# Conditioned transformer layers and graph attention over 32 sequences of 32 tokens

A Trainium2 kernel in raw Bass, and a series of changes to it. Each change is traced through the code, then its result is given.

The kernel holds 32 sequences of 32 tokens as eight 128-row tiles, split into two chunks of four tiles each. Every compute engine walks `schedule()`, which runs each stage of `ORDER` for chunk 0 and then for chunk 1. The Tensor engine forms products and transposes in four PSUM banks per chunk, the Vector engine does normalisation, softmax maxima and residuals, and the Scalar engine does exponentials, Gelu and most copies out of PSUM. The Pool engine takes inverse roots into `rstd[c]`, spreads half of the value blocks into `vb`, and adds attention outputs into `y[0][c]`. Only hand-written semaphores order the engines, most of them one per chunk and counted up from stage to stage.

## The inputs

The reference program's inputs, by name, type and shape:

~~~text
x: float32 [32, 32, 128]
cond_1024: float32 [32, 128]
mask_BxSxSx11_ik0: int32 [32, 32, 32, 11]
L1_cond_Wc: float32 [128, 768]
L1_cond_bc: float32 [768]
L1_cond_Wq: float32 [128, 128]
L1_cond_bq: float32 [128]
L1_cond_Wk: float32 [128, 128]
L1_cond_bk: float32 [128]
L1_cond_Wv: float32 [128, 128]
L1_cond_bv: float32 [128]
L1_cond_Wo: float32 [128, 128]
L1_cond_bo: float32 [128]
L1_cond_W1: float32 [128, 512]
L1_cond_b1: float32 [512]
L1_cond_W2: float32 [512, 128]
L1_cond_b2: float32 [128]
L2_cond_W_self: float32 [128, 256]
L2_cond_b_self: float32 [128]
L2_cond_w_bias: float32 [11]
L2_cond_b_bias: float32 []
L2_cond_Wq: float32 [2, 128, 128]
L2_cond_bq: float32 [2, 128]
L2_cond_Wk: float32 [2, 128, 128]
L2_cond_bk: float32 [2, 128]
L2_cond_Wout: float32 [2, 16, 8, 128]
L2_cond_bout: float32 [2, 128]
L3_cond_norm1_w: float32 [128]
L3_cond_film1_w: float32 [128, 256]
L3_cond_film1_b: float32 [256]
L3_cond_q_w: float32 [128, 128]
L3_cond_q_b: float32 [128]
L3_cond_k_w: float32 [128, 128]
L3_cond_k_b: float32 [128]
L3_cond_v_w: float32 [128, 128]
L3_cond_v_b: float32 [128]
L3_cond_proj_w: float32 [128, 128]
L3_cond_proj_b: float32 [128]
L3_cond_norm2_w: float32 [128]
L3_cond_film2_w: float32 [128, 256]
L3_cond_film2_b: float32 [256]
L3_cond_mlp_w1: float32 [128, 512]
L3_cond_mlp_b1: float32 [512]
L3_cond_mlp_w2: float32 [512, 128]
L3_cond_mlp_b2: float32 [128]
~~~

## The kernel

This version passes the check below. Parts that the changes do not touch are left out, as marked.

~~~python
from contextlib import ExitStack
import numpy as np
import concourse.bass as bass
from concourse import mybir
F32 = mybir.dt.float32
I32 = mybir.dt.int32
BF16 = mybir.dt.bfloat16
ALU = mybir.AluOpType
ACT = mybir.ActivationFunctionType
AX = mybir.AxisListType
B, S, D = 32, 32, 128
P = 128
BT = P // S
NT = B // BT
NC = 2
T = NT // NC
CB = T * BT
CW = T * P
NH, DH = 16, 8
J, R = 4, 4
MLP = 4
NONGT = 20
NL = 11
VW = R * DH + R
NEG = -9000000000000000.0
LN_EPS, RMS_EPS = 1e-5, 1e-6
LN_MIN = 2.0 ** -64
LOG_TINY, LOG_HUGE = -103.97, 88.8
KEEP = 0.9
PARTS = 3
TOPK = D // 2
ORDER = ("stats0", "apply0", "mod0", "qkv0", "soft0", "turn0", "values0", "yt0", "wo0", "res0",
# ... lines 33 to 37 left out
def schedule():
    return [(name, c) for name in ORDER for c in range(NC)]
COLS = {}
# ... lines 41 to 44 left out
NCOL = sum(n for _, n in COLS.values())
def _places(parts):
    at, out = 0, {}
    for name, n in parts:
        out[name] = at
        at += n
    return out, at
# ... lines 52 to 55 left out
CAT, CN = _places((("ident", P), ("sel", NT * B), ("rmask", R)))
def build(nc, x, cond, condT, adj, cols, w1, w2, w3, consts, selT_d, rows, wb, out):
    ctx = ExitStack()
    with ctx:
        def sb(name, shape, dt=F32):
            return ctx.enter_context(nc.sbuf_tensor(name, shape, dt))
        def sem(name):
            return ctx.enter_context(nc.semaphore(name))
        def sems(name):
            return [sem(f"{name}{c}") for c in range(NC)]
        def per_chunk(name, shape, dt=F32):
            return [sb(f"{name}{c}", shape, dt) for c in range(NC)]
        bank = [[ctx.enter_context(nc.psum_tensor(f"bank{c}_{i}", [P, CW], F32)) for i in range(4)]
# ... lines 69 to 134 left out
        yT = [xn[c][:, :, :].rearrange("p t d -> p (t d)") for c in range(NC)]
        wlab = [kx[0][c][:, :, :, :].rearrange("p b r k -> p (b r k)")[:, 0:T * S * NL]
                .rearrange("p (g l) -> p g l", l=NL) for c in range(NC)]
        hid = [pr[c][:, :, :, :, :].rearrange("p i t r k -> p i (t r k)") for c in range(NC)]
        zsel = per_chunk("zsel", [PARTS * B, CW], BF16)
        edgeb = per_chunk("edgeb", [P, 2, T, S])
        s3 = per_chunk("s3", [P, T, S])
        mx3 = per_chunk("mx3", [P, T])
        sm3 = per_chunk("sm3", [P, T])
        p3 = per_chunk("p3", [P, T, BT, S])
        v3 = vS[0]
        ld_x = sems("ld_x")
        ld_cond, ld_const, ld_selT, ld_cols, ld_w1, ld_w2, ld_w3, ld_adj = (sem(n) for n in (
            "ld_cond", "ld_const", "ld_selT", "ld_cols", "ld_w1", "ld_w2", "ld_w3", "ld_adj"))
        (const_set, score_mm, score_in, clip_set, ln_done, keys_done, l0_chain, mask_done, negexp,
         silu_chain, silu_done, mods_mm, mods_done, pool_chain, l3w_mm, l3w_done,
         qself_mm, qself_done, bqs_done, films_mm, bias_done, part_done) = (sem(n) for n in (
             "const_set", "score_mm", "score_in", "clip_set", "ln_done", "keys_done", "l0_chain",
             "mask_done", "negexp", "silu_chain", "silu_done", "mods_mm", "mods_done", "pool_chain",
             "l3w_mm", "l3w_done", "qself_mm", "qself_done", "bqs_done", "films_mm",
             "bias_done", "part_done"))
        (mask_mm, x_ready, stats, aggr, rstd_done, xn_done, xt_done, mod_half, xm_done, qkv_mm, q_in,
         k_in, v_in, vb_done, vb_pool, b2_added, logits, biased, max_done, sub_done, exp_done, pt_mm, pt_in,
         pv_mm, rs_done, y_done, yt_mm, yt_in, wo_mm, gate_done, gt_mm, up_mm, gelu_done, down_mm,
         x1t_mm, x1t_in, rowsum_mm, z_done, self_mm, self_in, eb_done, ysum, selft_mm, rel_done,
         sc3_mm, mx3_done, sub3, exp3, sum3, nrm3, pt3_done, y3_mm, stored) = (sems(n) for n in (
             "mask_mm", "x_ready", "stats", "aggr", "rstd_done", "xn_done", "xt_done", "mod_half",
             "xm_done", "qkv_mm", "q_in", "k_in", "v_in", "vb_done", "vb_pool", "b2_added", "logits", "biased",
             "max_done", "sub_done", "exp_done", "pt_mm", "pt_in", "pv_mm", "rs_done", "y_done",
             "yt_mm", "yt_in", "wo_mm", "gate_done", "gt_mm", "up_mm", "gelu_done", "down_mm",
             "x1t_mm", "x1t_in", "rowsum_mm", "z_done", "self_mm", "self_in", "eb_done", "ysum",
             "selft_mm", "rel_done", "sc3_mm", "mx3_done", "sub3", "exp3", "sum3", "nrm3",
             "pt3_done", "y3_mm", "stored"))
        def colof(name, i=0):
            at = COLS[name][0] + i
            return col[:, at:at + 1]
        def keys_of(a):
            return S if a == 0 else NONGT
        def buf(a):
            return 0 if a in (0, 1) else 1
        def expand_values(eng, a, c, b4, r):
            src = vS[buf(a)][c][S * b4:S * b4 + S, :, :].rearrange("p t (j d) -> p t j d", j=J)
            return eng.tensor_copy(vb[buf(a)][c][S * r:S * r + S, :, b4, :, DH * r:DH * r + DH],
                                   src[:, :, :, DH * r:DH * r + DH])
        DVE_B4, POOL_B4 = (0, 1), (2, 3)
        CH = range(NC)
        block = ctx.enter_context(nc.Block())
        @block.sync
        def _(sp):
            xv = x.rearrange("(t p) d -> p t d", p=P)
            sp.dma_start(cst[:, :], consts).then_inc(ld_const, 16)
            for c in CH:
                sp.dma_start(xin[c][:, :, :], xv[:, T * c:T * c + T, :]).then_inc(ld_x[c], 16)
            sp.dma_start(selT[:, :], selT_d).then_inc(ld_selT, 16)
            sp.dma_start(w1s[:, :], w1).then_inc(ld_w1, 16)
            sp.dma_start(w3s[:, :], w3).then_inc(ld_w3, 16)
            sp.dma_start(adjs[:, :, :], adj.rearrange("(t p) e -> p t e", p=P)).then_inc(ld_adj, 16)
            sp.dma_start(wbb[:, :], wb.partition_broadcast(P)).then_inc(ld_adj, 16)
            sp.dma_start(rowb[:, :, :].rearrange("p a d -> p (a d)"),
                         rows.partition_broadcast(P)).then_inc(ld_w3, 16)
            sp.dma_start(w2s[:, :], w2).then_inc(ld_w2, 16)
            ov = out.rearrange("(t p) d -> p t d", p=P)
            for c in CH:
                sp.wait_ge(x_ready[c], 6)
                sp.dma_start(ov[:, T * c:T * c + T, :], xres[c][:, :, :]).then_inc(stored[c], 16)
            for c in CH:
                sp.wait_ge(stored[c], 16)
        @block.gpsimd
        def _(pool):
            steps = [0]
            copies = [0] * NC
            def chain(ins):
                steps[0] += 1
                ins.then_inc(pool_chain, 1)
                pool.wait_ge(pool_chain, steps[0])
            for c in CH:
                for a in range(2):
                    chain(pool.memset(vb[a][c][:, :, :, :, :], 0.0))
                    chain(pool.memset(pr2[c][:, :, :, :, NONGT:], 0.0) if a == 0
                          else pool.memset(p3[c][:, :, :, :], 0.0))
                    for r in range(R):
                        chain(pool.memset(vb[a][c][S * r:S * r + S, :, :, :, R * DH + r], 1.0))
            chain(pool.memset(ones96[:, :], 1.0))
            pool.memset(half[:, :], -0.5).then_inc(const_set, 1)
            pool.wait_ge(const_set, 1)
            pool.wait_ge(ld_cols, 16)
            pool.wait_ge(ld_const, 16)
            for a, kb in enumerate((colof("bk1"), colof("bk2", 0), colof("bk2", 1))):
                pool.tensor_scalar(kbias[:, a, :], rmask, kb, None, ALU.mult)
            pool.tensor_scalar(bqs[:, 0:1], colof("bq1"), 1.0 / DH, None, ALU.mult)
            pool.tensor_scalar(bqs[:, 1:2], colof("bq2", 0), DH ** -0.5, None, ALU.mult)
            pool.tensor_scalar(bqs[:, 2:3], colof("bq2", 1), DH ** -0.5, None, ALU.mult)
            pool.tensor_scalar(bqs[:, 3:4], colof("bq3"), D ** -0.5, None, ALU.mult).then_inc(bqs_done, 1)
            def inverse_root(n, c):
                pool.wait_ge(aggr[c], n + 1)
                if n < 2:
                    chain(pool.tensor_scalar(var[c][:, :], mv[c][:, :, 1], LN_EPS, None, ALU.add))
                else:
                    chain(pool.tensor_tensor(var[c][:, :], mv[c][:, :, 0], mv[c][:, :, 0], ALU.mult))
                    chain(pool.tensor_tensor(var[c][:, :], var[c][:, :], mv[c][:, :, 1], ALU.add))
                    chain(pool.tensor_scalar(var[c][:, :], var[c][:, :], RMS_EPS, None, ALU.add))
                pool.tensor_tensor(rstd[c][:, :], var[c][:, :], half[:, :], ALU.pow).then_inc(rstd_done[c], 1)
                pool.wait_ge(rstd_done[c], n + 1)
            pool.wait_ge(ld_w3, 32)
            chain(pool.tensor_tensor(bout[:, :], rowb[:, 0, :], rowb[:, 1, :], ALU.add))
            def stage(name, c):
                if name in ("stats0", "stats1", "stats2", "stats3"):
                    inverse_root(int(name[-1]), c)
                elif name in ("soft0", "soft1", "soft2"):
                    pool.wait_ge(v_in[c], int(name[-1]) + 1)
                    for b4 in POOL_B4:
                        for r in range(R):
                            done = expand_values(pool, int(name[-1]), c, b4, r)
                            done.then_inc(vb_pool[c], 1)
                            copies[c] += 1
                            pool.wait_ge(vb_pool[c], copies[c])
                elif name == "mod3":
                    pool.wait_ge(xn_done[c], 4)
                    pool.tensor_tensor(xres[c][:, :, :], xres[c][:, :, :],
                                       rowb[:, 3, :].unsqueeze(1).to_broadcast([P, T, D]), ALU.add)\
                        .then_inc(b2_added[c], 1)
                elif name == "values1":
                    pool.wait_ge(y_done[c], 4)
                    v0 = y[0][c][:, :, :, :, :].rearrange("p t h j d -> p t (h j d)")
                    bb = bout[:, :].unsqueeze(1).to_broadcast([P, T, D])
                    pool.tensor_tensor(v0, v0, bb, ALU.add).then_inc(ysum[c], 1)
                    pool.wait_ge(ysum[c], 1)
                elif name == "values2":
                    pool.wait_ge(y_done[c], 6)
                    pool.wait_ge(ysum[c], 1)
                    f0 = y[0][c][:, :, :, :, :].rearrange("p t h j d -> p (t h j d)")
                    f1 = y[1][c][:, :, :, :, :].rearrange("p t h j d -> p (t h j d)")
                    pool.tensor_tensor(f0, f0, f1, ALU.add).then_inc(ysum[c], 1)
            for name, c in schedule():
                stage(name, c)
        @block.scalar
        def _(act):
            act.dma_start(condr[:, :], cond).then_inc(ld_cond, 16)
            act.dma_start(condc[:, :], condT).then_inc(ld_cond, 16)
            act.dma_start(col[:, :], cols).then_inc(ld_cols, 16)
            act.wait_ge(clip_set, 1)
            act.activation(lnr[:, :], rclip[:, :], ACT.Ln).then_inc(ln_done, 1)
            act.wait_ge(ld_cond, 32)
            act.activation(expc[:, :], condc[:, :], ACT.Exp, scale=-1.0).then_inc(negexp, 1)
            def evac_qkv(a, c):
                i, n = buf(a), a
                sc = (1.0 / DH, DH ** -0.5, DH ** -0.5, D ** -0.5)[a]
                act.wait_ge(qkv_mm[c], 3 * n + 1)
                act.activation(qT[i][c][:, :], bank[c][1][:, :], ACT.Identity,
                               bias=bqs[:, a:a + 1], scale=sc).then_inc(q_in[c], 1)
                act.wait_ge(qkv_mm[c], 3 * n + 2)
                if a == 3:
                    act.activation(kT[c][:, :], bank[c][2][:, :], ACT.Identity, bias=colof("bk3"))\
# ... lines 288 to 295 left out
            def exponentials(a, c):
                w, kn = (pr if a == 0 else pr2), keys_of(a)
                for j in range(J):
                    act.wait_ge(sub_done[c], 4 * a + j + 1)
                    v = w[c][:, j, :, :, 0:kn].rearrange("p t r k -> p (t r) k")
                    act.activation(v, v, ACT.Exp).then_inc(exp_done[c], 1)
            def evac_weights(a, c):
                for j in range(J):
                    act.wait_ge(pt_mm[c], 4 * a + j + 1)
                    act.activation(pT[c][:, j, :], bank[c][j][:, :], ACT.Copy).then_inc(pt_in[c], 1)
            def gelus(m, c):
                name = ("b11", "b13")[m]
                for i in range(MLP):
                    act.wait_ge(up_mm[c], MLP * m + i + 1)
                    act.activation(hid[c][:, i, :], bank[c][(i + 1) % 4][:, :], ACT.Gelu,
                                   bias=colof(name, i)).then_inc(gelu_done[c], 1)
            act.wait_ge(bqs_done, 1)
            def stage(name, c):
                if name in ("qkv0", "qkv1", "qkv2", "qkv3"):
                    evac_qkv(int(name[-1]), c)
                elif name in ("soft0", "soft1", "soft2"):
                    exponentials(int(name[-1]), c)
                elif name in ("turn0", "turn1", "turn2"):
                    evac_weights(int(name[-1]), c)
                elif name == "yt0":
                    act.wait_ge(yt_mm[c], 1)
                    act.activation(yT[c], bank[c][2][:, :], ACT.Identity, bias=colof("bv1"))\
                        .then_inc(yt_in[c], 1)
                elif name in ("up0", "up1"):
                    gelus(int(name[-1]), c)
                elif name == "x1t":
                    act.wait_ge(x1t_mm[c], 1)
                    act.activation(xm[c][:, :], bank[c][0][:, :], ACT.Copy).then_inc(x1t_in[c], 1)
                elif name == "self":
                    act.wait_ge(self_mm[c], 1)
                    act.activation(xm[c][:, :], bank[c][2][:, :], ACT.Identity, bias=colof("bself"))\
                        .then_inc(self_in[c], 1)
                elif name == "score3":
                    act.wait_ge(sub3[c], 1)
                    act.activation(s3[c][:, :, :], s3[c][:, :, :], ACT.Exp).then_inc(exp3[c], 1)
# ... lines 336 to 338 left out
        def _(dve):
            count = [0]
            def chain(ins):
                count[0] += 1
                ins.then_inc(l0_chain, 1)
                dve.wait_ge(l0_chain, count[0])
            def edge_bias(c):
                tc = slice(T * c, T * c + T)
                lab = adjs[:, tc, :].rearrange("p t (s l) -> p (t s) l", l=NL)
                e = edges[:, tc, :].rearrange("p t s -> p (t s)")
                eb = ebias[:, tc, :].rearrange("p t s -> p (t s)")
                dve.tensor_tensor(wlab[c], lab, wbb[:, 0:NL].unsqueeze(1).to_broadcast([P, T * S, NL]), ALU.mult)
                chain(dve.tensor_reduce(e, lab, AX.X, ALU.add))
                dve.tensor_reduce(eb, wlab[c], AX.X, ALU.add)
                chain(dve.tensor_scalar(e, e, 0.0, NEG, ALU.is_le, ALU.mult))
                chain(dve.tensor_scalar(eb, eb, wbb[:, NL:NL + 1], None, ALU.add))
                chain(dve.tensor_tensor(edgeb[c][:, 0, :, :], edges[:, tc, :], ebias[:, tc, :], ALU.add))
                dve.transpose(edgeb[c][:, 1, :, :], edgeb[c][:, 0, :, :]).then_inc(eb_done[c], 1)
            def split(dst, src, k, done):
                left = src
                for i in range(PARTS - 1):
                    chain(dve.tensor_copy(dst[B * i:B * i + B, :], left))
                    chain(dve.tensor_copy(rest[:, k + 1, :], dst[B * i:B * i + B, :]))
                    chain(dve.tensor_tensor(rest[:, k, :], left, rest[:, k + 1, :], ALU.subtract))
                    left = rest[:, k, :]
                dve.tensor_copy(dst[B * (PARTS - 1):B * PARTS, :], left).then_inc(done, 1)
            dve.wait_ge(ld_cond, 32)
            dve.tensor_scalar(rclip[:, :], condr[:, :], LN_MIN, None, ALU.max).then_inc(clip_set, 1)
            dve.tensor_scalar(rzero[:, :], condr[:, :], LN_MIN, -1e30, ALU.is_lt, ALU.mult)
            dve.tensor_scalar(keepc[:, :], condr[:, :], KEEP, None, ALU.is_lt)
            dve.wait_ge(ld_selT, 16)
            for i in range(PARTS):
                dve.tensor_copy(selTb[B * i:B * i + B, :], selT[:, :])
            dve.wait_ge(negexp, 1)
            chain(dve.tensor_scalar(expc[:, :], expc[:, :], 1.0, None, ALU.add))
            chain(dve.reciprocal(expc[:, :], expc[:, :]))
            dve.tensor_tensor(siluc[:, :], expc[:, :], condc[:, :], ALU.mult).then_inc(silu_done, 1)
            dve.wait_ge(ld_cols, 16)
            dve.tensor_copy(bv3b[:, :], colof("bv3").to_broadcast([P, P])).then_inc(bias_done, 1)
            dve.wait_ge(score_mm, 1)
            dve.tensor_scalar(score[:, :], bank[0][0][0:B, 0:D], 1.0 / S, None, ALU.mult).then_inc(score_in, 1)
            dve.wait_ge(score_in, 1)
            chain(dve.reciprocal(iscore[:, :], score[:, :]))
# ... lines 382 to 395 left out
                                     op0=ALU.is_ge, op1=ALU.mult)
            chain(dve.tensor_reduce(sums[:, 1:2], selsc[:, :], AX.X, ALU.add))
            chain(dve.reciprocal(sums[:, 2:3], sums[:, 1:2]))
            chain(dve.tensor_tensor(sums[:, 3:4], sums[:, 0:1], sums[:, 2:3], ALU.mult))
            chain(dve.tensor_scalar(cmask[:, :], cmask[:, :], sums[:, 3:4], None, ALU.mult))
            split(cmaskb, cmask[:, :], 0, mask_done)
            def normalise(n, c):
                dve.wait_ge(x_ready[c], (1, 2, 4, 5)[n])
                for t in range(T):
                    last = dve.bn_stats(st[c][:, t, :], xres[c][:, t, :])
                last.then_inc(stats[c], 1)
                dve.wait_ge(stats[c], n + 1)
                for t in range(T):
                    last = dve.bn_aggr(mv[c][:, t, :], st[c][:, t, :])
                last.then_inc(aggr[c], 1)
            def apply_norm(n, c):
                dve.wait_ge(rstd_done[c], n + 1)
                for t in range(T):
                    if n < 2:
                        last = dve.tensor_scalar(xn[c][:, t, :], xres[c][:, t, :], mv[c][:, t, 0:1],
                                                 rstd[c][:, t:t + 1], ALU.subtract, ALU.mult)
                    else:
                        last = dve.tensor_scalar(xn[c][:, t, :], xres[c][:, t, :], rstd[c][:, t:t + 1],
                                                 None, ALU.mult)
                last.then_inc(xn_done[c], 1)
            def modulate(n, c):
                scale, shift = ((mods[:, 1, :], mods[:, 0, :]), (mods[:, 4, :], mods[:, 3, :]),
                                (films[:, 0, :], films[:, 1, :]), (films[:, 2, :], films[:, 3, :]))[n]
                mine = slice(CB * c, CB * c + CB)
                xv = xm[c][:, :].rearrange("p (b s) -> p b s", s=S)
                dve.wait_ge(xt_done[c], n + 1)
                dve.tensor_tensor(xv, bank[c][0][:, :].rearrange("p (b s) -> p b s", s=S),
                                  scale[:, mine].unsqueeze(2).to_broadcast([P, CB, S]), ALU.mult)\
                    .then_inc(mod_half[c], 1)
                dve.wait_ge(mod_half[c], n + 1)
                dve.tensor_tensor(xv, xv, shift[:, mine].unsqueeze(2).to_broadcast([P, CB, S]), ALU.add)\
                    .then_inc(xm_done[c], 1)
            def evac_values(a, c):
                dve.wait_ge(qkv_mm[c], 3 * a + 3)
                dve.tensor_copy(vS[buf(a)][c][:, :, :].rearrange("p t d -> p (t d)"), bank[c][3][:, :])\
                    .then_inc(v_in[c], 1)
            def subtract_max(a, c):
                w, kn = (pr if a == 0 else pr2), keys_of(a)
                def psum(j):
                    return bank[c][j][:, 0:T * R * kn].rearrange("p (g k) -> p g k", k=kn)
                def wgt(j):
                    return w[c][:, j, :, :, 0:kn].rearrange("p t r k -> p (t r) k")
                def bias(j):
                    dve.wait_ge(logits[c], 4 * a + j + 1)
                    eb = edgeb[c][:, a - 1, :, 0:kn].unsqueeze(2).to_broadcast([P, T, R, kn])
                    dve.tensor_tensor(w[c][:, j, :, :, 0:kn],
                                      bank[c][j][:, 0:T * R * kn].rearrange("p (t r k) -> p t r k", t=T, r=R),
                                      eb, ALU.add).then_inc(biased[c], 1)
                def largest(j):
                    if a == 0:
                        dve.wait_ge(logits[c], 4 * a + j + 1)
                    else:
                        dve.wait_ge(biased[c], 4 * (a - 1) + j + 1)
                    dve.tensor_reduce(mx[c][:, j, :], psum(j) if a == 0 else wgt(j), AX.X, ALU.max)\
                        .then_inc(max_done[c], 1)
                def less(j):
                    dve.wait_ge(max_done[c], 4 * a + j + 1)
                    dve.tensor_tensor(wgt(j), psum(j) if a == 0 else wgt(j),
                                      mx[c][:, j, :].unsqueeze(2).to_broadcast([P, T * R, kn]),
                                      ALU.subtract).then_inc(sub_done[c], 1)
                for j in range(J + 2):
                    if a > 0 and j < J:
                        bias(j)
                    if 1 <= j <= J:
                        largest(j - 1)
                    if j >= 2:
                        less(j - 2)
                    if j in DVE_B4:
                        dve.wait_ge(v_in[c], a + 1)
                        for r in range(R):
                            last = expand_values(dve, a, c, j, r)
                        last.then_inc(vb_done[c], 1)
            def outputs(a, c):
                for h in range(2):
                    n = 2 * a + h + 1
                    pv = bank[c][h][:, 0:T * 2 * VW].rearrange("p (g w) -> p g w", w=VW)
                    dve.wait_ge(pv_mm[c], n)
                    dve.reciprocal(rs[c][:, h, :].rearrange("p (g r) -> p g r", r=R),
                                   pv[:, :, R * DH:VW]).then_inc(rs_done[c], 1)
                    dve.wait_ge(rs_done[c], n)
                    yv = y[buf(a)][c][:, :, h, :, :].rearrange("p t j (r d) -> p t j r d", d=DH)
                    rv = rs[c][:, h, :].rearrange("p (t j r o) -> p t j r o", t=T, j=2, o=1)\
                        .to_broadcast([P, T, 2, R, DH])
                    dve.tensor_tensor(yv, pv[:, :, 0:R * DH].rearrange("p (t j) (r d) -> p t j r d", t=T, d=DH),
                                      rv, ALU.mult).then_inc(y_done[c], 1)
            def gate(m, c):
                src, name, k = ((bank[c][3], "bo1", 2), (bank[c][1], "b21", 5))[m]
                dve.wait_ge((wo_mm, down_mm)[m][c], 1)
                g = mods[:, k, CB * c:CB * c + CB].unsqueeze(2).to_broadcast([P, CB, S])
                dve.scalar_tensor_tensor(out=xm[c][:, :].rearrange("p (b s) -> p b s", s=S),
                                         in0=src[:, :].rearrange("p (b s) -> p b s", s=S),
                                         scalar=colof(name), in1=g, op0=ALU.add, op1=ALU.mult)\
                    .then_inc(gate_done[c], 1)
            def residual(n, src, done, at, c):
                dve.wait_ge(done[c], at)
                dve.tensor_tensor(xres[c][:, :, :], src[c].rearrange("p (t d) -> p t d", d=D),
                                  xres[c][:, :, :], ALU.add).then_inc(x_ready[c], 1)
            bank_of = [[bank[c][i][:, :] for c in CH] for i in range(4)]
            dve.wait_ge(mods_mm, 1)
            dve.wait_ge(ld_cols, 16)
            for k in range(6):
# ... lines 502 to 509 left out
            dve.tensor_scalar(films[:, 2, :], films[:, 2, :], colof("n2w"), None, ALU.mult)\
                .then_inc(mods_done, 1)
            dve.wait_ge(mods_done, 1)
            for c in CH:
                dve.wait_ge(mask_mm[c], 1)
                dve.tensor_tensor(xres[c][:, :, :], bank[c][3][:, :].rearrange("p (t d) -> p t d", d=D),
                                  xin[c][:, :, :], ALU.mult).then_inc(x_ready[c], 1)
            def small_weights():
                dve.wait_ge(l3w_mm, 1)
                dve.tensor_copy(wvp[:, :], bank[0][2][:, 0:D])
                dve.tensor_copy(qself[:, :], bank[0][2][0:B, D:2 * D])
                dve.wait_ge(ld_w3, 32)
                dve.tensor_tensor(bvp[:, :], bank[0][2][:, 2 * D:3 * D], rowb[:, 2, :], ALU.add)\
                    .then_inc(l3w_done, 1)
                dve.wait_ge(l3w_done, 1)
            def score3(c):
                sc = bank[c][0][:, 0:T * S].rearrange("p (t k) -> p t k", k=S)
# ... lines 527 to 531 left out
                dve.wait_ge(exp3[c], 1)
                dve.tensor_reduce(sm3[c][:, :], s3[c][:, :, :], AX.X, ALU.add).then_inc(sum3[c], 1)
                dve.wait_ge(sum3[c], 1)
                dve.reciprocal(sm3[c][:, :], sm3[c][:, :]).then_inc(sum3[c], 1)
# ... lines 536 to 544 left out
            def stage(name, c):
                if name in ("stats0", "stats1", "stats2", "stats3"):
                    normalise(int(name[-1]), c)
                elif name in ("apply0", "apply1", "apply2", "apply3"):
                    apply_norm(int(name[-1]), c)
                elif name in ("mod0", "mod1", "mod2", "mod3"):
                    if (name, c) == ("mod0", 0):
                        small_weights()
                    modulate(int(name[-1]), c)
                elif name in ("qkv0", "qkv1", "qkv2"):
                    evac_values(int(name[-1]), c)
                elif name in ("soft0", "soft1", "soft2"):
                    subtract_max(int(name[-1]), c)
                elif name in ("values0", "values1", "values2"):
                    outputs(int(name[-1]), c)
                elif name == "wo0":
                    gate(0, c)
                elif name == "res0":
                    residual(1, bank_of[0], gt_mm, 1, c)
                elif name == "up0":
                    if c == 0:
                        split(qselfb, qself[:, :], 2, part_done)
                    dve.wait_ge(ld_adj, 32)
                    edge_bias(c)
                elif name == "down0":
                    gate(1, c)
                elif name == "res1":
                    residual(2, bank_of[0], gt_mm, 2, c)
                elif name == "rowsum":
                    dve.wait_ge(rowsum_mm[c], 1)
                    dve.scalar_tensor_tensor(out=zsel[c][:, :], in0=bank[c][1][0:PARTS * B, :], scalar=0.0,
                                             in1=selTb[:, CW * c:CW * c + CW], op0=ALU.not_equal,
                                             op1=ALU.mult).then_inc(z_done[c], 1)
                elif name == "rel":
                    dve.wait_ge(selft_mm[c], 1)
                    dve.wait_ge(ysum[c], 2)
                    dve.tensor_tensor(xn[c][:, :, :].rearrange("p t d -> p (t d)"), bank[c][2][:, :],
                                      y[0][c][:, :, :, :, :].rearrange("p t h j d -> p (t h j d)"),
                                      ALU.add).then_inc(rel_done[c], 1)
                    dve.wait_ge(rel_done[c], 1)
                    dve.scalar_tensor_tensor(out=xres[c][:, :, :], in0=xn[c][:, :, :], scalar=0.0,
                                             in1=xres[c][:, :, :], op0=ALU.max, op1=ALU.add)\
                        .then_inc(x_ready[c], 1)
                elif name == "qkv3":
                    dve.wait_ge(qkv_mm[c], 12)
                    dve.tensor_tensor(v3[c][:, :, :], bank[c][3][:, :].rearrange("p (t d) -> p t d", d=D),
                                      bvp[:, :].unsqueeze(1).to_broadcast([P, T, D]), ALU.add)\
                        .then_inc(v_in[c], 1)
                elif name == "score3":
                    score3(c)
                elif name == "y3":
                    residual(4, bank_of[1], y3_mm, 1, c)
                elif name == "down1":
                    dve.wait_ge(b2_added[c], 1)
                    residual(5, bank_of[1], down_mm, 2, c)
            for name, c in schedule():
                stage(name, c)
        @block.tensor
        def _(pe):
            def w1of(name, i=0, n=D):
                return w1s[:, W1AT[name] + i * D:W1AT[name] + i * D + n]
            def w2of(name, i=0):
                return w2s[:, W2AT[name] + i * D:W2AT[name] + i * D + D]
            def w3of(name, i=0):
                return w3s[:, W3AT[name] + i * D:W3AT[name] + i * D + D]
            def turn(dst, src, c):
                for t in range(T):
                    last = pe.transpose(dst[:, P * t:P * t + P], src(t), ident)
                return last
            pe.wait_ge(ld_const, 16)
            for t in range(NT):
                if t % T == 0:
# ... lines 617 to 619 left out
            last.then_inc(score_mm, 1)
            pe.wait_ge(silu_done, 1)
            pe.wait_ge(ld_w1, 16)
            for k in range(6):
                pe.matmul(bank[1][0][:, B * k:B * k + B], w1of("wc", k), siluc[:, :], start=True, stop=True)
            pe.wait_ge(ld_w3, 32)
            for k in range(4):
                last = pe.matmul(bank[1][0][:, B * (6 + k):B * (7 + k)], w3of(("film1", "film2")[k // 2], k % 2),
                                 condc[:, :], start=True, stop=True)
            last.then_inc(mods_mm, 1)
            pe.wait_ge(mask_done, 1)
            for c in CH:
                for t in range(T):
                    g = T * c + t
                    last = pe.matmul(bank[c][3][:, P * t:P * t + P], selTb[:, P * g:P * g + P], cmaskb[:, :],
                                     start=True, stop=True)
                last.then_inc(mask_mm[c], 1)
            pe.wait_ge(ld_w2, 16)
            pe.matmul(bank[0][2][:, 0:D], w3of("wvT"), w3of("wp"), start=True, stop=True)
            pe.matmul(bank[0][2][0:B, D:2 * D], condc[:, :], w2of("wsq"), start=True, stop=True)
            pe.wait_ge(bias_done, 1)
            pe.matmul(bank[0][2][:, 2 * D:3 * D], bv3b[:, :], w3of("wp"), start=True, stop=True)\
                .then_inc(l3w_mm, 1)
            def xn_turn(n, c):
                pe.wait_ge(xn_done[c], n + 1)
                turn(bank[c][0], lambda t: xn[c][:, t, :], c).then_inc(xt_done[c], 1)
            def qkv(a, c):
                if a == 0:
                    src, wq, wk, wv = xm[c], w1of("wq"), w1of("wk"), w1of("wv")
                    pe.wait_ge(xm_done[c], 1)
                    pe.wait_ge(l3w_done, 1)
                elif a < 3:
                    src, wq, wk, wv = xm[c], w2of("wq", a - 1), w2of("wk", a - 1), w2of("wv", a - 1)
                    pe.wait_ge(self_in[c], 1)
                    if a == 2:
                        pe.wait_ge(q_in[c], a)
                else:
                    src, wq, wk, wv = xm[c], w3of("wq"), w3of("wk"), wvp[:, :]
                    pe.wait_ge(xm_done[c], 3)
                pe.matmul(bank[c][1][:, :], wq, src[:, :], start=True, stop=True).then_inc(qkv_mm[c], 1)
                kn = S if a in (0, 3) else NONGT
                if a == 2:
                    pe.wait_ge(k_in[c], a)
                pe.matmul(bank[c][2][:, 0:CB * kn], wk,
                          src[:, :].rearrange("p (b s) -> p b s", s=S)[:, :, 0:kn],
                          start=True, stop=True).then_inc(qkv_mm[c], 1)
                if a == 2:
                    pe.wait_ge(v_in[c], a)
                for t in range(T):
                    last = pe.matmul(bank[c][3][:, P * t:P * t + P], src[:, P * t:P * t + P], wv,
                                     start=True, stop=True)
                last.then_inc(qkv_mm[c], 1)
            def scores(a, c):
                i, kn = buf(a), keys_of(a)
                pe.wait_ge(k_in[c], a + 1)
                pe.wait_ge(q_in[c], a + 1)
                pe.wait_ge(v_in[c], a + 1)
                if a == 1:
                    pe.wait_ge(q_in[c], 3)
                    pe.wait_ge(k_in[c], 3)
                    pe.wait_ge(v_in[c], 3)
                if a == 2:
                    pe.wait_ge(y_done[c], 4)
# ... lines 683 to 685 left out
                        for b4 in range(BT):
                            b = BT * t + b4
                            last = pe.matmul(
                                bank[c][j][S * b4:S * b4 + S, R * kn * t:R * kn * (t + 1)],
                                qT[i][c][rows4, S * b:S * b + S],
                                kx[i][c][rows4, b, :, 0:kn], start=True, stop=True)
                    last.then_inc(logits[c], 1)
            def turn_weights(a, c):
                w = pr if a == 0 else pr2
                for j in range(J):
                    pe.wait_ge(exp_done[c], 4 * a + j + 1)
                    turn(bank[c][j], lambda t: w[c][:, j, t, :, :].rearrange("p r k -> p (r k)"), c)\
                        .then_inc(pt_mm[c], 1)
            def values(a, c):
                pe.wait_ge(vb_done[c], len(DVE_B4) * (a + 1))
                pe.wait_ge(vb_pool[c], len(POOL_B4) * R * (a + 1))
                for h in range(2):
                    pe.wait_ge(pt_in[c], 4 * a + 2 * h + 2)
                    for t in range(T):
                        for g in range(2):
                            for b4 in range(BT):
                                j = 2 * h + g
                                at = VW * (2 * t + g)
                                last = pe.matmul(
                                    bank[c][h][S * b4:S * b4 + S, at:at + VW],
                                    pT[c][:, j, P * t + S * b4:P * t + S * b4 + S],
                                    vb[buf(a)][c][:, t, b4, j, :], start=True, stop=True)
                    last.then_inc(pv_mm[c], 1)
            def mlp(m, c):
                w = (w1of, w3of)[m]
                pe.wait_ge(xm_done[c], (2, 4)[m])
                for i in range(MLP):
                    pe.matmul(bank[c][(i + 1) % 4][:, :], w("w1", i), xm[c][:, :], start=True, stop=True)\
                        .then_inc(up_mm[c], 1)
# ... lines 720 to 733 left out
            def stage(name, c):
# ... lines 735 to 753 left out
                elif name in ("res0", "res1"):
                    pe.wait_ge(gate_done[c], 1 + int(name[-1]))
                    turn(bank[c][0], lambda t: xm[c][:, P * t:P * t + P], c).then_inc(gt_mm[c], 1)
                elif name in ("up0", "up1"):
# ... lines 758 to 760 left out
                elif name == "x1t":
                    pe.wait_ge(x_ready[c], 3)
                    turn(bank[c][0], lambda t: xres[c][:, t, :], c).then_inc(x1t_mm[c], 1)
                elif name == "rowsum":
                    pe.wait_ge(x1t_in[c], 1)
# ... lines 766 to 768 left out
                elif name == "self":
                    pe.wait_ge(z_done[c], 1)
                    pe.wait_ge(part_done, 1)
                    pe.matmul(bank[c][2][:, :], qselfb[:, :], zsel[c][:, :], start=False, stop=True)\
                        .then_inc(self_mm[c], 1)
# ... lines 774 to 776 left out
                elif name == "score3":
                    pe.wait_ge(q_in[c], 4)
                    pe.wait_ge(k_in[c], 4)
                    for t in range(T):
# ... lines 781 to 786 left out
                elif name == "y3":
                    pe.wait_ge(pt3_done[c], 1)
                    pe.wait_ge(v_in[c], 4)
                    for t in range(T):
                        last = pe.matmul(bank[c][1][:, P * t:P * t + P],
# ... lines 792 to 797 left out
    def n(name):
        return np.asarray(a[name])
    def split(w):
        return np.concatenate([w[i:i + D] for i in range(0, w.shape[0], D)], axis=1)
    def cat(*parts):
        return np.ascontiguousarray(np.concatenate(parts, axis=1))
# ... lines 804 to 831 left out
def kernel(**inputs):
    import concourse.bacc as bacc
    from concourse.bass_utils import run_bass_kernel_spmd
    nc = bacc.Bacc("TRN2", target_bir_lowering=False, num_devices=1)
    arrays = _layout(inputs)
    aps = {k: nc.dram_tensor(f"in_{k}", v.shape, mybir.dt.from_np(v.dtype), kind="ExternalInput").ap()
           for k, v in arrays.items()}
    out = nc.dram_tensor("out", (B * S, D), F32, kind="ExternalOutput").ap()
    build(nc, out=out, **aps)
    done = run_bass_kernel_spmd(nc, [{f"in_{k}": v for k, v in arrays.items()}], core_ids=[0])
    return done.results[0]["out"].reshape(B, S, D)
~~~

## The check

Each version is built for the chip and then run in the instruction-level simulator with its race detector on. The run must end, and the outputs must be finite and agree with the reference within bounds. A version can fail by a data race (a PSUM bank conflict among them), a semaphore race, a deadlock, NaN or inf, wrong values, a read of memory that it has not written, or a refusal by the build. The simulator fills memory that was never written with NaN and refuses most reads of bytes that still belong to an earlier tile.

## Change 1, to the kernel above

~~~diff
--- before.py
+++ after.py
@@ -147,18 +147,18 @@
         ld_cond, ld_const, ld_selT, ld_cols, ld_w1, ld_w2, ld_w3, ld_adj = (sem(n) for n in (
             "ld_cond", "ld_const", "ld_selT", "ld_cols", "ld_w1", "ld_w2", "ld_w3", "ld_adj"))
         (const_set, score_mm, score_in, clip_set, ln_done, keys_done, l0_chain, mask_done, negexp,
-         silu_chain, silu_done, mods_mm, mods_done, pool_chain, l3w_mm, l3w_done,
-         qself_mm, qself_done, bqs_done, films_mm, bias_done, part_done) = (sem(n) for n in (
+         silu_done, mods_mm, mods_done, pool_chain, l3w_mm, l3w_done,
+         qself_mm, bqs_done, bias_done, part_done) = (sem(n) for n in (
              "const_set", "score_mm", "score_in", "clip_set", "ln_done", "keys_done", "l0_chain",
-             "mask_done", "negexp", "silu_chain", "silu_done", "mods_mm", "mods_done", "pool_chain",
-             "l3w_mm", "l3w_done", "qself_mm", "qself_done", "bqs_done", "films_mm",
+             "mask_done", "negexp", "silu_done", "mods_mm", "mods_done", "pool_chain",
+             "l3w_mm", "l3w_done", "qself_mm", "bqs_done",
              "bias_done", "part_done"))
-        (mask_mm, x_ready, stats, aggr, rstd_done, xn_done, xt_done, mod_half, xm_done, qkv_mm, q_in,
+        (mask_mm, x_ready, stats, aggr, square_done, var_done, rstd_done, xn_done, xt_done, mod_half, xm_done, qkv_mm, q_in,
          k_in, v_in, vb_done, vb_pool, b2_added, logits, biased, max_done, sub_done, exp_done, pt_mm, pt_in,
          pv_mm, rs_done, y_done, yt_mm, yt_in, wo_mm, gate_done, gt_mm, up_mm, gelu_done, down_mm,
          x1t_mm, x1t_in, rowsum_mm, z_done, self_mm, self_in, eb_done, ysum, selft_mm, rel_done,
          sc3_mm, mx3_done, sub3, exp3, sum3, nrm3, pt3_done, y3_mm, stored) = (sems(n) for n in (
-             "mask_mm", "x_ready", "stats", "aggr", "rstd_done", "xn_done", "xt_done", "mod_half",
+             "mask_mm", "x_ready", "stats", "aggr", "square_done", "var_done", "rstd_done", "xn_done", "xt_done", "mod_half",
              "xm_done", "qkv_mm", "q_in", "k_in", "v_in", "vb_done", "vb_pool", "b2_added", "logits", "biased",
              "max_done", "sub_done", "exp_done", "pt_mm", "pt_in", "pv_mm", "rs_done", "y_done",
              "yt_mm", "yt_in", "wo_mm", "gate_done", "gt_mm", "up_mm", "gelu_done", "down_mm",
@@ -408,6 +408,17 @@
                 for t in range(T):
                     last = dve.bn_aggr(mv[c][:, t, :], st[c][:, t, :])
                 last.then_inc(aggr[c], 1)
+                dve.wait_ge(aggr[c], n + 1)
+                if n < 2:
+                    dve.tensor_scalar(var[c][:, :], mv[c][:, :, 1], LN_EPS, None, ALU.add)\
+                        .then_inc(var_done[c], 1)
+                else:
+                    dve.tensor_tensor(var[c][:, :], mv[c][:, :, 0], mv[c][:, :, 0], ALU.mult)\
+                        .then_inc(square_done[c], 1)
+                    dve.wait_ge(square_done[c], n - 1)
+                    dve.scalar_tensor_tensor(out=var[c][:, :], in0=mv[c][:, :, 1], scalar=RMS_EPS,
+                                             in1=var[c][:, :], op0=ALU.add, op1=ALU.add)\
+                        .then_inc(var_done[c], 1)
             def apply_norm(n, c):
                 dve.wait_ge(rstd_done[c], n + 1)
                 for t in range(T):
~~~

The change drops `silu_chain`, `qself_done` and `films_mm`, adds `square_done` and `var_done` per chunk, and makes `normalise` compute `var[c]` on the Vector engine while `inverse_root` stays as it was. Two things are to be checked: whether the waits on `square_done[c]` match its increments for every `n` that reaches them, and whether all accesses to `var[c]` from `normalise` and `inverse_root` are ordered against each other.

In `normalise`, `.then_inc(square_done[c], 1)` sits in the `else` branch, which only n = 2 and n = 3 take. It brings each chunk's count to 1 and then 2, and `dve.wait_ge(square_done[c], n - 1)` asks for 1 and then 2. At n = 0 and n = 1 neither line runs, so these waits match.

`var[c]` now has two writers at every n. The Vector engine writes it behind `dve.wait_ge(aggr[c], n + 1)`, and Pool writes it in `inverse_root` behind `pool.wait_ge(aggr[c], n + 1)`. One increment, from the last `bn_aggr`, releases both. The Vector write raises `var_done[c]`, but up to its `pow`, `inverse_root` waits only for `aggr[c]` and its own `pool_chain`. Between `aggr[c]` and its write, `normalise` waits for nothing from Pool.

For chunk 0 at n = 0 the two writes into `var[0]` therefore have no order, which is a data race. Both form the same sum there. At n = 2 the Vector `scalar_tensor_tensor` can follow Pool's add of `mv[c][:, :, 1]` and count that term twice.

Verdict: it fails with a data race.

Result: the version failed with a data race.

~~~text
RaceCondition: Single-core race (core 0)
WRITE(var0) without proper synchronization with prior op WRITE(var0) which is DVE instruction #67, but this WRITE is only synchronized with DVE instructions through #66.
Prior Instruction I-628 : DVE TensorScalarPtr wait:S[aggr0]>=1 out=[dt.float32@var0_set:[[4, 128], [1, 4]]] in=[dt.float32@mv0_set+1:[[8, 128], [2, 4]], 0.00001] op0=AluOpType.add reverse0=False op1=AluOpType.bypass reverse1=False apply_transpose=False is_tensor_scalar_addr=False is_scalar_tensor_tensor=False is_tensor_tensor_scan=False negate_second_output=False  update:S[var_done0]++1
[cut]
~~~

## Change 2, to the kernel above

~~~diff
--- before.py
+++ after.py
@@ -234,7 +234,6 @@
                     chain(pool.tensor_tensor(var[c][:, :], var[c][:, :], mv[c][:, :, 1], ALU.add))
                     chain(pool.tensor_scalar(var[c][:, :], var[c][:, :], RMS_EPS, None, ALU.add))
                 pool.tensor_tensor(rstd[c][:, :], var[c][:, :], half[:, :], ALU.pow).then_inc(rstd_done[c], 1)
-                pool.wait_ge(rstd_done[c], n + 1)
             pool.wait_ge(ld_w3, 32)
             chain(pool.tensor_tensor(bout[:, :], rowb[:, 0, :], rowb[:, 1, :], ALU.add))
             def stage(name, c):
~~~

The change removes the wait on `rstd_done[c]` that the Pool engine made in `inverse_root` right after issuing the `pow` that writes `rstd[c]`. Two things are to be checked: whether each `pow` has finished reading `var[c]` before the next `inverse_root` for that chunk overwrites it, and whether every read of `rstd[c]` in `apply_norm` falls between the write it needs and the following one.

`inverse_root(n + 1, c)` overwrites `var[c]` only after `aggr[c]` reaches n + 2, which `normalise(n + 1, c)` raises after `x_ready[c]` reaches 2, 4 or 5. Count 2 comes from `res0`, listed after `apply0`. Count 4 lies behind the first MLP, which starts at `xm_done[c]` 2. Count 5 needs `v_in[c]` 4, which follows `xm_done[c]` 3. Each thus lies behind `apply_norm(n, c)`, whose first line is `dve.wait_ge(rstd_done[c], n + 1)`. That increment rides on the `pow` itself, so the `pow` has finished with `var[c]`.

`apply_norm(n, c)` reads `rstd[c]` in four instructions after that same wait, so the write it needs has landed. The next `pow` stands behind `aggr[c]` n + 2, and the Vector queue is strict FIFO, so all four reads come first.

Pool's cross-partition copies are covered too. `soft0` waits for `v_in[0]` 1 and `soft1` for `v_in[0]` 2, both raised on the Vector queue after `apply0` or `apply1` has waited for both chunks.

Verdict: it passes the check.

Result: the version passed the check.

## Change 3, on top of change 2

~~~diff
--- before.py
+++ after.py
@@ -257,7 +257,6 @@
                     v0 = y[0][c][:, :, :, :, :].rearrange("p t h j d -> p t (h j d)")
                     bb = bout[:, :].unsqueeze(1).to_broadcast([P, T, D])
                     pool.tensor_tensor(v0, v0, bb, ALU.add).then_inc(ysum[c], 1)
-                    pool.wait_ge(ysum[c], 1)
                 elif name == "values2":
                     pool.wait_ge(y_done[c], 6)
                     pool.wait_ge(ysum[c], 1)
~~~

The change removes the Pool engine's wait on `ysum[c]` at the end of the `values1` stage, directly after the add of `bout` into `y[0][c]`. Two things are to be checked: whether the `values2` add reads `y[0][c]` only after the `values1` add has completed, and whether `ysum[c]` reaching 2 in the `rel` stage means that both adds have landed.

`values2` issues `pool.wait_ge(ysum[c], 1)` before its add, and the first increment of `ysum[c]` rides on the `values1` add, so it fires on completion. The second add therefore starts after the first has landed, and 2 in `rel` means both. These two places hold.

The Pool neighbours decide. `scores(2, c)` waits for `y_done[c]` 4, which `outputs(1, c)` raises in `values1`, so `soft2` follows `values1`. Chunk 1's add is then followed by chunk 0's first copy, with b4 = 2 and r = 0. That copy waits only for `v_in[0]` 3, which `scores(1, 0)` already required, and which says nothing of `ysum[1]`.

The Trainium skill's GPSIMD page says that consecutive Pool instructions are no barrier between the Q7 cores. Core 4 can still be reading partitions 64–79 of `y[0][1]` for the add while core 0, serving the copy's first 16 partitions, reads partitions 64–79 of `vS[1][0]`. Two cores reading the same 16 partitions with no order between them is a data race.

Verdict: it fails with a data race.

Result: the version failed with a data race.

~~~text
RaceCondition: Serialization hazard (Pool instruction with Q7 core 4 reading SBUF partitions 64-79 then Pool instruction with Q7 core 0 reading SBUF partitions 64-79): the earlier instruction is Pool instruction #81 and engine Pool is only synchronized with Pool instructions through #79 when the current instruction issues; two Q7 cores both reading, or both writing, the same 16 SBUF partitions at the same time can corrupt data and hang the Pool engine (seen on trn2 hardware). Make the Pool engine wait for the earlier instruction's completion before it issues the current one.
Earlier instruction:
I-221 :  PL TensorTensor wait:S[y_done1]>=4 out=[dt.float32@y0_1_set:[[512, 128], [1, 512]]] in=[dt.float32@y0_1_set:[[512, 128], [1, 512]], dt.float32@bout_set:[[128, 128], [0, 4], [1, 128]]] op=AluOpType.add  update:S[ysum1]++1
Current instruction:
[cut]
~~~

## Change 4, on top of change 2

~~~diff
--- before.py
+++ after.py
@@ -172,10 +172,12 @@
             return S if a == 0 else NONGT
         def buf(a):
             return 0 if a in (0, 1) else 1
-        def expand_values(eng, a, c, b4, r):
-            src = vS[buf(a)][c][S * b4:S * b4 + S, :, :].rearrange("p t (j d) -> p t j d", j=J)
-            return eng.tensor_copy(vb[buf(a)][c][S * r:S * r + S, :, b4, :, DH * r:DH * r + DH],
-                                   src[:, :, :, DH * r:DH * r + DH])
+        def expand_values(eng, a, c, b4):
+            for r in range(R):
+                src = vS[buf(a)][c][S * b4:S * b4 + S, :, :].rearrange("p t (j d) -> p t j d", j=J)
+                last = eng.tensor_copy(vb[buf(a)][c][S * r:S * r + S, :, b4, :, DH * r:DH * r + DH],
+                                       src[:, :, :, DH * r:DH * r + DH])
+            return last
         DVE_B4, POOL_B4 = (0, 1), (2, 3)
         CH = range(NC)
         block = ctx.enter_context(nc.Block())
@@ -202,7 +204,6 @@
         @block.gpsimd
         def _(pool):
             steps = [0]
-            copies = [0] * NC
             def chain(ins):
                 steps[0] += 1
                 ins.then_inc(pool_chain, 1)
@@ -242,11 +243,8 @@
                 elif name in ("soft0", "soft1", "soft2"):
                     pool.wait_ge(v_in[c], int(name[-1]) + 1)
                     for b4 in POOL_B4:
-                        for r in range(R):
-                            done = expand_values(pool, int(name[-1]), c, b4, r)
-                            done.then_inc(vb_pool[c], 1)
-                            copies[c] += 1
-                            pool.wait_ge(vb_pool[c], copies[c])
+                        last = expand_values(pool, int(name[-1]), c, b4)
+                    last.then_inc(vb_pool[c], 1)
                 elif name == "mod3":
                     pool.wait_ge(xn_done[c], 4)
                     pool.tensor_tensor(xres[c][:, :, :], xres[c][:, :, :],
@@ -257,7 +255,6 @@
                     v0 = y[0][c][:, :, :, :, :].rearrange("p t h j d -> p t (h j d)")
                     bb = bout[:, :].unsqueeze(1).to_broadcast([P, T, D])
                     pool.tensor_tensor(v0, v0, bb, ALU.add).then_inc(ysum[c], 1)
-                    pool.wait_ge(ysum[c], 1)
                 elif name == "values2":
                     pool.wait_ge(y_done[c], 6)
                     pool.wait_ge(ysum[c], 1)
@@ -466,9 +463,7 @@
                         less(j - 2)
                     if j in DVE_B4:
                         dve.wait_ge(v_in[c], a + 1)
-                        for r in range(R):
-                            last = expand_values(dve, a, c, j, r)
-                        last.then_inc(vb_done[c], 1)
+                        expand_values(dve, a, c, j).then_inc(vb_done[c], 1)
             def outputs(a, c):
                 for h in range(2):
                     n = 2 * a + h + 1
@@ -697,7 +692,7 @@
                         .then_inc(pt_mm[c], 1)
             def values(a, c):
                 pe.wait_ge(vb_done[c], len(DVE_B4) * (a + 1))
-                pe.wait_ge(vb_pool[c], len(POOL_B4) * R * (a + 1))
+                pe.wait_ge(vb_pool[c], a + 1)
                 for h in range(2):
                     pe.wait_ge(pt_in[c], 4 * a + 2 * h + 2)
                     for t in range(T):
~~~

The change moves the loop over `r` into `expand_values`, has Pool increment `vb_pool[c]` once per `soft` stage with `values` waiting for `a + 1`, and drops the `ysum[c]` wait in `values1`. Two things are to be checked: whether all Pool copies into `vb` have landed when `vb_pool[c]` reaches `a + 1`, and whether the `values1` add into `y[0][c]` completes before `values2` reads it.

Each `soft` stage issues eight Pool copies, two b4 by four r, and the eighth increments `vb_pool[c]`. Each copy spans 32 partitions, served by cores 0 and 1 counted from its first partition. The skill's TensorE page calls GPSIMD strict FIFO per Q7 core, so the eighth copy's completion covers the other seven. The counts 1, 2, 3 match `a + 1`.

`values2` keeps its own `pool.wait_ge(ysum[c], 1)` ahead of its add, so the `values1` add completes first. This place holds as well.

Next comes the step from `soft1` to `values1` on Pool. Chunk 0's add waits for `y_done[0]` 4, which follows `pv_mm[0]` and so `vb_pool[0]` 2. That covers chunk 0's copies only, while chunk 1's eight were issued after them and Pool waits for none. Core 0 can still be reading partitions 64–79 of `vS[0][1]` for a b4 = 2 copy while core 4 reads partitions 64–79 of `y[0][0]`: a data race. The missing `ysum[c]` wait opens the same conflict between chunk 1's add and `soft2`, later on the queue.

Verdict: it fails with a data race.

Result: the version failed with a data race.

~~~text
RaceCondition: Serialization hazard (Pool instruction with Q7 core 0 reading SBUF partitions 64-79 then Pool instruction with Q7 core 4 reading SBUF partitions 64-79): the earlier instruction is Pool instruction #75 and engine Pool is only synchronized with Pool instructions through #71 when the current instruction issues; two Q7 cores both reading, or both writing, the same 16 SBUF partitions at the same time can corrupt data and hang the Pool engine (seen on trn2 hardware). Make the Pool engine wait for the earlier instruction's completion before it issues the current one.
Earlier instruction:
I-181 :  PL TensorCopy out=[dt.float32@vb0_1_set+221496:[[2304, 32], [576, 4], [36, 4], [1, 8]]] in=[dt.float32@vS0_1_set+32792:[[512, 32], [32, 16], [1, 8]]] 
Current instruction:
[cut]
~~~
